# A change to a kernel

A Trainium2 kernel in Tile. Each change is traced through the code before it is run; then its result is given, and at the end why.

## The inputs

From the reference program:

~~~python
kernel_name = 'mk_conv_preact_d2_conv_nchw16_601811'
def setup_inputs(seed: int = 0):
    np.random.seed(seed)
    _w = jnp.asarray
    def _rec_inputs():
        import jax
        import jax.numpy as jnp
        _gk = jax.random.key(seed)
        x = -0.0003929 + 0.9999 * jax.random.normal(jax.random.fold_in(_gk, 1), (16, 16, 256, 256), jnp.float32)
        return x
    x = _rec_inputs()
    def _L0_conv_setup():
        import jax, jax.numpy as jnp
        import numpy as np
        K_SIZE = 3
        PAD = K_SIZE // 2
        def _diag_L(n, k):
            half = k // 2
            d = np.zeros(n, dtype=np.float32)
            d[:half] = 1.0
            d[n - half:] = 1.0
            if 2 * half < k:
                d[half] = 1.0
            return d
        def _circular_pad(w, H, W, k, p):
            w = jnp.roll(jnp.pad(jnp.flip(w, -1), ((0, 0), (0, 0), (0, 0), (0, W - k))), -p, axis=-1)
            w = jnp.roll(jnp.pad(jnp.flip(w, -2), ((0, 0), (0, 0), (0, H - k), (0, 0))), -p, axis=-2)
            return w
        key = jax.random.key(seed)
        kx, kw = jax.random.split(key)
        x = jax.random.normal(kx, (16, 16, 256, 256), dtype=jnp.float32)
        weight = jax.random.normal(kw, (16, 16, 3, 3), dtype=jnp.float32) * (2.0 / (16 * 9)) ** 0.5
        return {'x': x, 'weight': weight}
    _L0_conv_all = _L0_conv_setup()
    _L0_conv_in = {k: v for k, v in _L0_conv_all.items() if k in ('weight', )}
    del _L0_conv_all
    def _L1_conv_setup():
        import jax, jax.numpy as jnp
        import numpy as np
        TWO_PI = 2.0 * np.pi
        def _fftfreq(n, d):
            k = (jnp.arange(n) + n // 2) % n - n // 2
            return k.astype(jnp.float32) / (n * d)
        key = jax.random.key(seed)
        ks = jax.random.split(key, 7)
        B, Cin, Cout, Ny, Nx, M1, M2 = (16, 16, 16, 256, 256, 4, 4)
        scale = 1.0 / (Cin * Cout)
        def crand(k, shape):
            kr, ki = jax.random.split(k)
            return (scale * jax.random.uniform(kr, shape) + 1j * scale * jax.random.uniform(ki, shape)).astype(jnp.complex64)
        x = jax.random.normal(ks[0], (B, Cin, Ny, Nx), dtype=jnp.float32)
        ty = jnp.arange(Ny, dtype=jnp.float32).reshape(1, Ny)
        tx = jnp.arange(Nx, dtype=jnp.float32).reshape(1, Nx)
        weights_pole1 = crand(ks[1], (Cin, Cout, M1))
        weights_pole2 = crand(ks[2], (Cin, Cout, M2))
        weights_residue = crand(ks[3], (Cin, Cout, M1, M2))
        return {'x': x, 'ty': ty, 'tx': tx, 'weights_pole1': weights_pole1, 'weights_pole2': weights_pole2, 'weights_residue': weights_residue}
    _L1_conv_all = _L1_conv_setup()
    _L1_conv_in = {k: v for k, v in _L1_conv_all.items() if k in ('ty', 'tx', 'weights_pole1', 'weights_pole2', 'weights_residue', )}
    del _L1_conv_all
    return {
        "x": x,
        "L0_conv_weight": _L0_conv_in["weight"],
        "L1_conv_ty": _L1_conv_in["ty"],
        "L1_conv_tx": _L1_conv_in["tx"],
        "L1_conv_weights_pole1": _L1_conv_in["weights_pole1"],
        "L1_conv_weights_pole2": _L1_conv_in["weights_pole2"],
        "L1_conv_weights_residue": _L1_conv_in["weights_residue"],
    }
~~~

## The kernel

This version passes the check below. Parts that the changes do not touch are left out, as marked.

~~~python
from contextlib import ExitStack
import numpy as np
import concourse.bass as bass
import concourse.tile as tile
from concourse import mybir
from concourse._compat import with_exitstack
FP = mybir.dt.float32
AF = mybir.ActivationFunctionType
ALU = mybir.AluOpType
AX = mybir.AxisListType
PSUM = bass.MemoryType.PSUM
DRAM = bass.MemoryType.DRAM
B = 16
C = 16
N = 256
P = 128
PI = float(np.pi)
@with_exitstack
def conv_then_laplace_kernel(ctx: ExitStack, tc: tile.TileContext, a: dict, out: bass.AP):
    nc = tc.nc
    x = a["x"]
    cp = ctx.enter_context(tc.tile_pool(name="const", bufs=1))
    dp = ctx.enter_context(tc.tile_pool(name="scratch", bufs=1, space=DRAM))
    def load_consts():
        for t, src in later_loads:
            nc.sync.dma_start(out=t, in_=src)
    later_loads = []
    def const(name, shape):
        t = cp.tile(shape, FP, name=name, tag=name)
        later_loads.append((t, a[name]))
        return t
    cols = const("cols", [P, 24])
    kmask = const("kmask", [P, C])
    fold2 = const("fold2", [P, 2, 64])
    o2 = cp.tile([P, B, 2, 16], FP, name="o2", tag="o2")
    proj = cp.tile([P, 2, B, 16, 2], FP, name="proj", tag="proj")
    jmat = cp.tile([P, 3, P], FP, name="jmat", tag="jmat")
    def pitched(name, rows, row, *split):
        t = dp.tile([P, rows * (row + 256) + 1024], FP, name=name, tag=name)
        t = t[:, 0 : rows * (row + 256)].rearrange("p (r n) -> p r n", r=rows)[:, :, 0:row]
        return t.rearrange("p r (i j n) -> p r i j n", i=split[0], j=split[1]) if split else t
    vD = []
    for b in range(B // 4):
        t = dp.tile([P, C, 8 * N + 256], FP, name=f"vD{b}", tag=f"vD{b}")
        vD.append(t[:, :, 0 : 8 * N].rearrange("p c (b h x) -> p c b h x", b=4, h=2))
    aD = pitched("aD", 2 * C, N * B)
    yD = pitched("yD", 2 * C, N * B, 4, 4)
    cD = dp.tile([P, 4, 8, N], FP, name="cD", tag="cD")
    hD = dp.tile([7, 2, 16, C * C * 4], FP, name="hD", tag="hD")
    eD = [dp.tile([n, P, C, 2, P], FP, name=f"eD{n}", tag=f"eD{n}") for n in (2, 1)]
    def omega(o, k, d):
        nc.vector.tensor_scalar(o, k, d, 2.0 * PI, ALU.mult, ALU.mult)
    step = cp.tile([P, 2, 2], FP, name="step", tag="step")
    rd = cp.tile([P, 2], FP, name="rd", tag="rd")
    later_loads.append((step[:, 0], a["ty"][:, 0:2].to_broadcast([P, 2])))
    later_loads.append((step[:, 1], a["tx"][:, 0:2].to_broadcast([P, 2])))
    def inverse_steps():
        nc.vector.tensor_tensor(rd, step[:, :, 1], step[:, :, 0], ALU.subtract)
        nc.vector.tensor_scalar(rd, rd, float(N), None, ALU.mult)
        nc.vector.reciprocal(rd, rd)
    ptab = ExitStack()
    tp = ptab.enter_context(tc.tile_pool(name="tables", bufs=1))
    vmr = tp.tile([P, 2, B, C], FP, name="vmr", tag="vmr")
    tabE = tp.tile([P, C + 1, P], FP, name="tabE", tag="tabE")
    tabO = tp.tile([P, C + 1, P], FP, name="tabO", tag="tabO")
    hB = tp.tile([P, 2, C, P], FP, name="hB", tag="hB")
    coef = [tp.tile([P, C, 4, 4, 2], FP, name=f"coef{j}", tag=f"coef{j}") for j in range(2)]
    later_loads.append((tabE[:, 0], a["trig"][:, 0]))
    later_loads.append((tabO[:, C], a["trig"][:, 1]))
    p1 = ExitStack()
    wp = p1.enter_context(tc.tile_pool(name="conv_w", bufs=1))
    xp = p1.enter_context(tc.tile_pool(name="xt", bufs=5))
    vp = p1.enter_context(tc.tile_pool(name="v_pair", bufs=3))
    fp = p1.enter_context(tc.tile_pool(name="v_far", bufs=2))
    jp = p1.enter_context(tc.tile_pool(name="junk", bufs=1))
    sp = p1.enter_context(tc.tile_pool(name="stats", bufs=2))
    sw = p1.enter_context(tc.tile_pool(name="setup", bufs=1))
    pc = p1.enter_context(tc.tile_pool(name="p_conv", bufs=6, space=PSUM))
    pst = p1.enter_context(tc.tile_pool(name="p_stat", bufs=1, space=PSUM))
    psu = p1.enter_context(tc.tile_pool(name="p_setup", bufs=1, space=PSUM))
    p1.enter_context(tc.manual_schedule())
    PARTS = range(0, 19, 2)
    def load_part(t, b, h, i, j):
        nc.sync.dma_start(
            out=t[:, i:j].rearrange("p (n r) x -> p n (r x)", r=2),
            in_=x[b][:, 8 * h + i // 2 : 8 * h + j // 2, 0 : 2 * (N + 2)],
        )
    def load_x(b, h):
        t = xp.tile([P, 18, N + 2], FP, name="xt", tag="xt")
        for i, j in zip(PARTS, PARTS[1:]):
            load_part(t, b, h, i, j)
        return t
    halves = {0: [load_x(0, 0), load_x(0, 1)]}
    def load1(name, shape, pool=wp):
        t = pool.tile(shape, FP, name=name, tag=name)
        nc.sync.dma_start(out=t, in_=a[name])
        return t
    wband = load1("wband", [P, 2, 3, 32], tp)
    imask = load1("imask", [P, 2, 3, 32], tp)
    g128 = load1("g128", [P, P], tp)
    m16 = load1("m16", [P, C], tp)
    pick = load1("pick", [P, P])
    own = m16[:, 0:C:2]
    load_consts()
    halves[1] = [load_x(1, h) for h in range(2)]
    nc.sync.dma_start(out=jmat, in_=a["jmat"])
    ones = tp.tile([P, P], FP, name="ones", tag="ones")
    nc.vector.memset(ones, 1.0)
    tiny = wp.tile([P, 8], FP, name="tiny", tag="tiny")
    nc.vector.memset(tiny, 1e-5)
    wsum = wp.tile([P, 2, 4, 32], FP, name="wsum", tag="xe")[:, 0]
    taps = wp.tile([P, 8], FP, name="taps", tag="taps")
    def sum_taps():
        nc.vector.tensor_reduce(wsum[:, 0], wband.rearrange("p h t m -> p m (h t)"), AX.X, ALU.add)
        nc.vector.tensor_scalar(wsum[:, 0], wsum[:, 0], 0.25, None, ALU.mult)
        for c in range(1, 4):
            nc.vector.tensor_copy(wsum[:, c], wsum[:, 0])
        ps = pst.tile([P, 512], FP, name="ps_stat", tag="ps_stat")
        nc.tensor.matmul(
            ps[:, 0:8], lhsT=wsum.rearrange("p c m -> p (c m)"), rhs=own, start=True, stop=True
        )
        nc.vector.tensor_scalar(taps, ps[:, 0:8], 16.0, None, ALU.mult)
    def newton(sd, var, tmp):
        st3 = nc.vector.scalar_tensor_tensor
        nc.vector.reciprocal(tmp, sd)
        st3(tmp, tmp, 0.5, var, ALU.mult, ALU.mult)
        st3(sd, sd, 0.5, tmp, ALU.mult, ALU.add)
    def x_stats(b):
        st = sp.tile([P, C, 6], FP, name="xst", tag="xst")
        def moments(j):
            r0 = 1 + 2 * (j % 8)
            nc.vector.bn_stats(st[:, j, :], halves[b][j // 8][:, r0 : r0 + 2, 1 : N + 1])
        for j in range(8):
            yield 36 - j, lambda: moments(j)
        for j in range(8, C):
            yield 25 - j // 2, lambda: moments(j)
        q = sp.tile([P, 80], FP, name="xq", tag="xq")
        both, sm, ss, var, sd, tmp, rs, nb = (
            q[:, 0:2], q[:, 2:18], *(q[:, 18 + 8 * j : 26 + 8 * j] for j in range(6))
        )
        mu = sm[:, 0:8]
        r, bias = q[:, 74:75], q[:, 75:76]
        each = wp.tile([P, 2, P], FP, name="xe", tag="xe")
        st3 = nc.vector.scalar_tensor_tensor
        def gather():
            nc.vector.bn_aggr(both, st)
            for j in range(2):
                st3(each[:, j], pick, both[:, j : j + 1], pick, ALU.mult, ALU.mult)
        yield 16, gather
        ps = []
        def spread():
            ps.append(pst.tile([P, 512], FP, name="ps_stat", tag="ps_stat"))
            nc.tensor.matmul(
                ps[0][:, 0:N],
                lhsT=ones,
                rhs=each.rearrange("p s k -> p (s k)"),
                start=True,
                stop=True,
            )
        yield 13, spread
        def variances():
            z = ps[0][:, 0:N].rearrange("p (s g m) -> p s g m", s=2, g=8)
            d, dd = (each[:, j].rearrange("p (g m) -> p g m", g=8) for j in range(2))
            nc.vector.tensor_reduce(sm.rearrange("p (s g) -> p s g", s=2), z, AX.X, ALU.add)
            total = mu.unsqueeze(2).to_broadcast([P, 8, 16])
            st3(d, total, -1 / 16, z[:, 0], ALU.mult, ALU.add)
            st3(dd, d, 1.0, d, ALU.mult, ALU.mult)
            nc.vector.tensor_reduce(ss, dd, AX.X, ALU.add)
            st3(ss, ss, 1.0, sm[:, 8:16], ALU.mult, ALU.add)
            st3(var, ss, 1 / 16, tiny, ALU.mult, ALU.add)
        yield 11, variances
        yield 8, lambda: nc.scalar.activation(sd, var, AF.Sqrt)
        wc = sp.tile([P, 2, 3, 32], FP, name="wc", tag="wc")
        def conv_weights():
            newton(sd, var, tmp)
            nc.vector.reciprocal(rs, sd)
            st3(tmp, rs, 16.0, own, ALU.mult, ALU.mult, accum_out=r)
            st3(
                wc.rearrange("p h t m -> p (h t m)"),
                wband.rearrange("p h t m -> p (h t m)"),
                r,
                imask.rearrange("p h t m -> p (h t m)"),
                ALU.mult,
                ALU.add,
            )
            st3(nb, mu, -1 / 16, rs, ALU.mult, ALU.mult)
            st3(tmp, nb, 1.0, taps, ALU.mult, ALU.mult, accum_out=bias)
            st3(tmp, mu, -1.0, own, ALU.mult, ALU.mult, accum_out=shift[:, b : b + 1])
            st3(shift2[:, b : b + 1], shift[:, b : b + 1], 1.0, shift[:, b : b + 1], ALU.mult, ALU.add)
            ready[b] = wc, bias
        yield 6, conv_weights
    sums = tp.tile([P, B, 12], FP, name="sums", tag="sums")
    shift = tp.tile([P, B], FP, name="shift", tag="shift")
    shift2 = tp.tile([P, B], FP, name="shift2", tag="shift2")
    def mirror(g, b, u, pair, hi):
        both, lo = pair[:, :, :, 0], pair[:, :, :, 1]
        nc.vector.scalar_tensor_tensor(
            both, lo, 1.0, hi, ALU.mult, ALU.add, accum_out=sums[:, b, u : u + 1]
        )
        nc.gpsimd.tensor_tensor(lo, lo, hi, ALU.subtract)
        folded.extend((g + 7 + k, b, u, pair, *divmod(k, 2)) for k in range(4))
        squared.append((g + 5, lambda: square(both, 4 + 2 * u, b, bias=shift2[:, b : b + 1])))
        squared.append((g + 7, lambda: square(lo, 5 + 2 * u, b)))
    def square(t, col, b, **by):
        junk = jp.tile([P, 4, N], FP, name="junk", tag="junk")
        nc.scalar.activation(
            junk,
            t.rearrange("p r j x -> p (r j) x"),
            AF.Square,
            accum_out=sums[:, b, col : col + 1],
            **by,
        )
    def conv(g):
        for c in range(4):
            for r in range(4):
                at = g if r < 2 else g - 3
                if not 0 <= at < 24 * B:
                    continue
                b, u, n = at // 24, at // 6 % 4, at % 6
                phase, tap = n // 3, n % 3
                if n == 0 and c == 0:
                    acc[r] = pc.tile([P, 2, N], FP, name="ps_conv", tag="ps_conv")
                q = 8 * (u % 2) + c + phase + (r < 2)
                rows = slice(32 * r, 32 * r + 32)
                nc.tensor.matmul(
                    acc[r][32 * c : 32 * c + 32],
                    lhsT=ready[b][0][rows, phase, tap],
                    rhs=halves[b][u // 2][rows, q : q + 5 : 4, 2 - tap : 2 - tap + N],
                    start=n == 0,
                    stop=n == 5,
                )
        for r in (0, 1) if g % 6 == 5 else (2, 3) if g % 6 == 2 else ():
            at = g if r < 2 else g - 3
            if not 0 <= at < 24 * B:
                continue
            b, u = at // 24, at // 6 % 4
            if r == 0:
                pair = vp.tile([P, 2, 2, 2, N], FP, name="pair", tag="pair")
                acc["v", 0] = pair, pair[:, :, :, 1]
            elif r == 2:
                far = fp.tile([P, 2, 2, N], FP, name="far", tag="far")
                acc["v", 1] = far, far
            to = acc["v", r // 2][1]
            nc.scalar.activation(to[:, r % 2], acc[r], AF.Identity, bias=ready[b][1])
            if r == 3:
                later.append((g + 2, lambda g=g, b=b, u=u, pair=acc["v", 0][0], hi=to: mirror(g, b, u, pair, hi)))
        while later and (later[0][0] <= g or g >= 24 * B + 2):
            later.pop(0)[1]()
        while squared and (squared[0][0] <= g or g >= 24 * B + 2):
            squared.pop(0)[1]()
        while folded and (folded[0][0] <= g or g >= 24 * B + 2):
            _, b, u, pair, r, t = folded.pop(0)
# ... lines 253 to 257 left out
    vs = tp.tile([P, 5, B], FP, name="vs", tag="vs")
    vrhs = tp.tile([P, 2, B, C], FP, name="vrhs", tag="vrhs")
    def v_stats(b0, b1, bank):
# ... lines 261 to 275 left out
        ps = bank()[:, 0:nb]
        nc.tensor.matmul(ps, lhsT=g128, rhs=mean, start=True, stop=True)
        yield
        nc.vector.tensor_copy(mu, ps)
# ... lines 280 to 292 left out
        ps = bank()[:, 0 : 2 * nb * C]
# ... lines 294 to 308 left out
    def make_poles():
        pz = sw.tile([P, 6 * 32, 16], FP, name="s_pz", tag="s_h")
# ... lines 311 to 315 left out
        top = sw.tile([P, 2], FP, name="s_top", tag="s_top")
# ... lines 317 to 344 left out
    def make_hat(side):
        hatT = wp.tile([P, 6 * N], FP, name="hatT", tag="hatT")
        hatT = hatT[:, 0 : 2 * N].rearrange("p (j e t) -> p j e t", j=2, e=2)
        nc.sync.dma_start(out=hatT, in_=a[f"hatT{side}"])
        om = sw.tile([P, 3], FP, name="s_kcol", tag="s_kcol")
# ... lines 350 to 353 left out
        for half in range(2):
            five = sw.tile([P, 6, n], FP, name="s_h", tag="s_h")
            pr, npi, m, sq, nb = tiles = [five[:, j] for j in range(5)]
            g, b2 = (sw.tile([P, n], FP, name=t, tag=t) for t in ("s_den0", "s_den1"))
# ... lines 358 to 398 left out
            for eo in range(2):
                hv = to[eo].rearrange("p i (m r) -> p i m r", r=2)[:, 8 * half : 8 * half + 8]
                for ri, parts in enumerate(((pr, sq), (npi, nb))):
                    def mm(ps, eo=eo, parts=parts):
                        for j, src in enumerate(parts):
                            nc.tensor.matmul(
                                ps, lhsT=hatT[:, j, eo], rhs=src, start=j == 0, stop=j == 1
                            )
                    def evict(ps, o=hv[:, :, :, ri]):
                        nc.scalar.copy(o, ps.rearrange("p (i m) -> p i m", i=8))
                    jobs.append((mm, evict, left))
            while left[0]:
                yield
    def make_coef():
        rs = sw.tile([P, C, 4, 2], FP, name="s_rs", tag="s_rs")
        nc.sync.dma_start(out=rs, in_=a["res_kq"])
        yield
        yield
        u = sw.tile([P, 4, C, 4], FP, name="s_u", tag="s_u")
        m0, m1 = cols[:, 0:1], cols[:, 1:2]
        rr, ri = rs[:, :, :, 0], rs[:, :, :, 1]
        nc.vector.tensor_scalar(u[:, 0], rr, m0, None, ALU.mult)
        nc.vector.tensor_scalar(u[:, 1], ri, m0, None, ALU.mult)
        nc.vector.tensor_scalar(u[:, 2], ri, m1, None, ALU.mult)
        nc.vector.tensor_scalar(u[:, 3], rr, m1, None, ALU.mult)
        nc.vector.tensor_tensor(u[:, 0], u[:, 0], u[:, 2], ALU.subtract)
        nc.vector.tensor_tensor(u[:, 1], u[:, 1], u[:, 3], ALU.add)
        nc.vector.tensor_scalar(u[:, 2], u[:, 1], -1.0, None, ALU.mult)
        for k in range(4):
            mk = cols[:, 12 + k : 13 + k]
            for part, s, src in ((0, 0, 0), (0, 1, 2), (1, 0, 1), (1, 1, 0)):
                nc.vector.tensor_scalar(coef[part][:, :, k, :, s], u[:, src], mk, None, ALU.mult)
        yield
    def make_c():
        space = wp.tile([P, 6 * N], FP, name="s_space", tag="hatT")
        om = space[:, 0:N]
        rk = space[:, N : N + 128].rearrange("p (k q r) -> p k q r", k=C, q=4)
        pk = space[:, N + 128 : N + 160].rearrange("p (k r) -> p k r", k=C)
        t1 = space[:, N + 160 : N + 224].rearrange("p (k q) -> p k q", k=C)
        z = space[:, 2 * N : 2 * N + 64].rearrange("p (j k) -> p j k", j=4)
        rc = space[:, 3 * N : 4 * N].rearrange("p (s k q r) -> p s k q r", s=2, k=C, q=4)
        nc.sync.dma_start(out=pk, in_=a["pole1_ip"])
        nc.sync.dma_start(out=rk, in_=a["res_ip"])
        nc.sync.dma_start(out=om, in_=a["kslot"].to_broadcast([P, N]))
        yield
        yield
        omega(om, om, rd[:, 0:1])
        npi, pr2, s0, tmp = (z[:, j] for j in range(4))
        m0, m1 = cols[:, 0:1], cols[:, 1:2]
        rr, ri = rk[:, :, :, 0], rk[:, :, :, 1]
        nc.vector.tensor_scalar(t1, ri, m1, 0.5, ALU.mult, ALU.mult)
        nc.vector.tensor_scalar(rc[:, 0, :, :, 0], rr, m0, 0.5, ALU.mult, ALU.mult)
        nc.vector.tensor_tensor(rc[:, 0, :, :, 0], rc[:, 0, :, :, 0], t1, ALU.subtract)
        nc.vector.tensor_scalar(t1, rr, m1, 0.5, ALU.mult, ALU.mult)
        nc.vector.tensor_scalar(rc[:, 0, :, :, 1], ri, m0, 0.5, ALU.mult, ALU.mult)
        nc.vector.tensor_tensor(rc[:, 0, :, :, 1], rc[:, 0, :, :, 1], t1, ALU.add)
        nc.vector.tensor_copy(rc[:, 1, :, :, 0], rc[:, 0, :, :, 0])
        nc.vector.tensor_scalar(rc[:, 1, :, :, 1], rc[:, 0, :, :, 1], -1.0, None, ALU.mult)
        nm1 = sw.tile([P, 1], FP, name="s_nm1", tag="s_nm1")
        nc.vector.tensor_scalar(nm1, m1, -1.0, None, ALU.mult)
        nc.vector.tensor_scalar(npi, pk[:, :, 1], -1.0, None, ALU.mult)
        nc.vector.tensor_tensor(pr2, pk[:, :, 0], pk[:, :, 0], ALU.mult)
        nc.vector.tensor_scalar(s0, pk[:, :, 0], m0, -1.0, ALU.mult, ALU.mult)
        nc.vector.tensor_scalar(tmp, npi, nm1, None, ALU.mult)
        nc.vector.tensor_tensor(s0, s0, tmp, ALU.add)
        yield
        yield
        left = []
        parts = sw.tile([P, 6, 2 * N], FP, name="s_parts", tag="s_h")
        for k0 in range(0, C, 2):
            while len(left) > 1 and left[-2][0]:
                yield
            at = k0 // 2 % 2
            den = sw.tile([P, 2, N], FP, name="s_cden", tag=f"s_den{at}")
            num = parts[:, at].rearrange("p (j n) -> p j n", j=2)
            for j in range(2):
                k = k0 + j
                nc.gpsimd.tensor_scalar(den[:, j], om, npi[:, k : k + 1], None, ALU.add)
                nc.gpsimd.tensor_tensor(den[:, j], den[:, j], den[:, j], ALU.mult)
                nc.gpsimd.tensor_scalar(den[:, j], den[:, j], pr2[:, k : k + 1], None, ALU.add)
                nc.gpsimd.tensor_scalar(num[:, j], om, nm1, s0[:, k : k + 1], ALU.mult, ALU.add)
                yield
                yield
            yield
            nc.vector.reciprocal(den[:, 0], den[:, 0])
            w = parts[:, 2 + at].rearrange(
                "p (o a s i m) -> p o a s i m", o=2, a=4, s=2, i=4
            )
            for odd in range(2):
                for st in range(2):
                    nc.gpsimd.tensor_tensor(
                        w[:, odd, :, st],
                        kmask.rearrange("p (a b) -> p a b", a=4)
                        .unsqueeze(3)
                        .to_broadcast([P, 4, 4, 8]),
                        rc[:, st, k0 + odd]
                        .rearrange("p a b -> p (a b)")
                        .unsqueeze(1)
                        .unsqueeze(1)
                        .to_broadcast([P, 4, 4, 8]),
                        ALU.mult,
                    )
            yield
            yield
            nc.vector.reciprocal(den[:, 1], den[:, 1])
            yield
            yield
            nc.gpsimd.tensor_tensor(num, num, den, ALU.mult)
            yield
            yield
            while left and left[-1][0]:
                yield
            left.append([2])
            c4 = parts[:, 4:6].rearrange("p a (i n) -> p (a i) n", i=2)
            for i0 in range(0, 4, 2):
                def mm(ps, i0=i0, num=num, w=w):
                    ps = ps.rearrange("p (i n) -> p i n", i=2)
                    for ii in range(2):
                        for odd in range(2):
                            halves_of = num[:, odd].rearrange("p (h n) -> p h n", h=2)
                            for st in range(2):
                                at = 64 * odd + 32 * st
                                nc.tensor.matmul(
                                    ps[at : at + 32, ii].rearrange("p (h n) -> p h n", h=2),
                                    lhsT=w[:, odd, i0 + ii, st].rearrange("p i m -> p (i m)"),
                                    rhs=halves_of[:, ::-1] if st else halves_of,
                                    start=True,
                                    stop=True,
                                )
                def evict(ps, i0=i0, c4=c4, k0=k0):
                    c = c4[:, i0 : i0 + 2]
                    ps = ps.rearrange("p (i n) -> p i n", i=2)
                    nc.scalar.copy(c, ps)
                    for odd in range(2):
                        rows = slice(64 * odd + 32, 64 * odd + 64)
                        nc.scalar.copy(c[rows, :, 0:N:P], ps[rows, :, P::-P])
                    if i0:
                        nc.sync.dma_start(out=cD[:, :, k0 // 2], in_=c4)
                jobs.append((mm, evict, left[-1]))
        while left[-1][0]:
            yield
    def chain(*gens):
        for gen in gens:
            yield from gen
    ready, acc, later, folded, squared, jobs = {}, {}, [], [], [], []
    for j, (_, piece) in enumerate(x_stats(0)):
        if j == 8:
            sum_taps()
        if j == 15:
            inverse_steps()
        piece()
    at_step = {}
    for b in range(1, B):
        at_step.setdefault(max(0, 24 * b - 38), []).append((b, x_stats(b)))
    going = []
    tables = chain(make_coef(), make_poles(), make_hat(0), make_hat(1), make_c())
    evicted = []
    def run_jobs(g, banks):
        for bank in banks:
            if jobs:
                mm, evict, left = jobs.pop(0)
                ps = bank.tile([P, 512], FP, name="ps_setup", tag=tags[bank])
                mm(ps)
                evicted.append((g + 1, lambda ps=ps, evict=evict: evict(ps), left))
        while evicted and evicted[0][0] <= g:
            _, evict, left = evicted.pop(0)
            evict()
            left[0] -= 1
    tags = {psu: "ps_setup", pst: "ps_stat"}
    slots = {11: (psu,), 3: (psu, pst), 19: (psu, pst)}
    early = v_stats(0, B - 4, lambda: pst.tile([P, 512], FP, name="ps_stat", tag="ps_stat"))
    for g in range(24 * B + 3):
        conv(g)
        past = g - 24 * (B - 4)
        if past in (12, 17, 20, 25, 28, 31):
            next(early, None)
        b, n = divmod(g, 24)
        if b + 2 < B and n % 12 > 2:
            h, k = n // 12, n % 12 - 3
            if k == 0:
                halves.setdefault(b + 2, []).append(
                    xp.tile([P, 18, N + 2], FP, name="xt", tag="xt")
                )
            load_part(halves[b + 2][h], b + 2, h, PARTS[k], PARTS[k + 1])
        for b, gen in at_step.get(g, ()):
            going.append([b, gen, next(gen)])
        for it in list(going):
            while it[2] is not None and g >= 24 * it[0] - it[2][0]:
                it[2][1]()
                it[2] = next(it[1], None)
            if it[2] is None:
                going.remove(it)
        run_jobs(g, (psu,) if n in slots and 12 <= past <= 31 else slots.get(n, ()))
        next(tables, None)
    for g in range(24 * B + 3, 48 * B):
        run_jobs(g, (psu, pst))
        if next(tables, "end") == "end" and not jobs and not evicted:
            break
    p1.close()
    p1 = ExitStack()
    def pool(stage, name, bufs=1, **kw):
        return stage.enter_context(tc.tile_pool(name=name, bufs=bufs, reuse_waits="tile", **kw))
    sp = pool(p1, "fold_y", 3)
    f1 = pool(p1, "fold_1")
    fp = pool(p1, "fold_2", 2)
    lp = pool(p1, "lines", 2)
    a0 = pool(p1, "spec_even")
    kp = pool(p1, "between")
    a1 = pool(p1, "spec_odd")
    kpp = pool(p1, "sines", 3)
    prp = pool(p1, "prod", 2)
    bp = pool(p1, "b_const")
    u0 = pool(p1, "u0")
    pa = pool(p1, "p_y", 3, space=PSUM)
    px = pool(p1, "p_x", 4, space=PSUM)
    pd = pool(p1, "p_d", space=PSUM)
    p1.enter_context(tc.manual_schedule())
    kp.tile([P, 1024], FP, name="between", tag="between")
    sgn = bp.tile([P, 2], FP, name="sgn", tag="sgn")
    m, n = cols[:, 16:17], cols[:, 17:18]
    def load_v(i, b0, eng=nc.sync):
        s = sp.tile([P, 4, 2, N], FP, name="s", tag="s")
        for j in range(0, 4, 2):
            eng.dma_start(out=s[:, j : j + 2], in_=vD[b0 // 4][:, i, j : j + 2])
        return s.rearrange("p b h x -> p h b x")
    def fold(i, b0, s):
        vf = f1.tile([P, 2, 2, 4, P], FP, name="vf", tag="vf")
        lo, hi = s[:, :, :, 0:P], s[:, :, :, N - 1 : P - 1 : -1]
        for j in range(4):
            nc.vector.scalar_tensor_tensor(
                vf[:, 0, 0, j], lo[:, 0, j], vmr[:, 1, b0 + j, i : i + 1], hi[:, 0, j], ALU.add, ALU.add
            )
        nc.vector.tensor_tensor(vf[:, 0, 1], lo[:, 1], hi[:, 1], ALU.add)
        vq = fp.tile([P, 2, 2, 4, 2, 64], FP, name="vq", tag="vq")
        def again(xo, eng):
            lo, hi = vf[:, xo, :, :, 0:64], vf[:, xo, :, :, P - 1 : 63 : -1]
            eng.tensor_tensor(vq[:, xo, :, :, 0], lo, hi, ALU.add)
            eng.tensor_tensor(vq[:, xo, :, :, 1], lo, hi, ALU.subtract)
        again(0, nc.vector)
        nc.vector.tensor_tensor(vf[:, 1], lo, hi, ALU.subtract)
        again(1, nc.gpsimd)
        return vq.rearrange("p e o b h x -> p e o b (h x)")
    def lines(i, b0, vf, t, j):
        for xo in range(2):
            ps = pa.tile([P, 512], FP, name="ps_y", tag="ps_y")
            nc.tensor.matmul(
                ps[:, 0:N],
                lhsT=vf[:, xo, 0, j],
                rhs=tabE[:, 0 : i + 2 : i + 1],
                start=True,
                stop=False,
                skip_group_check=True,
            )
            nc.tensor.matmul(
                ps[:, P : P + N],
                lhsT=vf[:, xo, 1, j],
                rhs=tabO[:, i : C + 1 : C - i],
                start=False,
                stop=True,
                skip_group_check=True,
            )
            nc.scalar.activation(
                t[:, xo, j].rearrange("p l n -> p (l n)"),
                ps[:, 0:384],
                AF.Copy,
                scale=vmr[:, 0, b0 + j, i : i + 1],
            )
    def columns(i, b0, t, spec, psd):
        for kq in range(4):
            rows = slice(32 * kq, 32 * kq + 32)
            for xo in range(2):
                nc.tensor.matmul(
                    psd[rows, b0 : b0 + 4],
                    lhsT=hB[:, xo, i, rows],
                    rhs=t[:, xo, :, 1, rows],
                    start=xo == 0,
                    stop=xo == 1,
                )
        pairs = []
        for j in range(0, 4, 2):
            ps = [px.tile([P, 2, 2, P], FP, name="ps_x", tag="ps_x") for _ in range(2)]
            for h in range(2):
                rows = slice(64 * h, 64 * h + 64)
                for xo in range(2):
# ... lines 683 to 689 left out
                    )
            pairs.append((j, *(z.rearrange("p b t f -> p t f b") for z in ps)))
        lo, hi = slice(0, P), slice(P, N)
        st = nc.vector.scalar_tensor_tensor
        qs = []
        for j, even, odd in pairs:
            q = kpp.tile([P, 2, P, 2], FP, name="q", tag="q")
            nc.scalar.copy(q, odd)
            qs.append(q)
        for (j, even, odd), q in zip(pairs, qs):
            bs = slice(b0 + j, b0 + j + 2)
# ... lines 701 to 703 left out
            st(spec[:, 1, hi, bs], even[:, 1], n, q[:, 0], ALU.mult, ALU.subtract)
        return pairs, qs
    def first_slots(b0, spec, pairs, qs):
        flat = spec.rearrange("p r f b -> p (r f) b")
        for (j, even, odd), q in zip(pairs, qs):
            bs = slice(b0 + j, b0 + j + 2)
            nc.vector.tensor_copy(flat[:, 0:385:384, bs], even[:, :, 0])
            nc.gpsimd.tensor_tensor(
                flat[:, 256:127:-128, bs],
                q[:, :, 0],
                sgn.unsqueeze(2).to_broadcast([P, 2, 2]),
                ALU.mult,
            )
    def project(i, psd):
        for part in range(2):
            cf = coef[part][:, i].rearrange("p k q s -> p (k q s)")
            cf = cf.unsqueeze(1).to_broadcast([P, B, 32])
            ac = proj[:, part].rearrange("p b m s -> p b (m s)")
            if i == 0:
                nc.vector.tensor_tensor(ac, psd, cf, ALU.mult)
            else:
                pr = prp.tile([P, B, 32], FP, name="pr", tag="pr")
                nc.vector.tensor_tensor(pr, psd, cf, ALU.mult)
                nc.gpsimd.tensor_tensor(ac, ac, pr, ALU.add)
# ... lines 728 to 731 left out
    p2k = kp.tile([P, 32, 2], FP, name="p2k", tag="p2k")
    nc.sync.dma_start(out=p2k, in_=a["pole2_k"])
    omg = kp.tile([P, 33, 4], FP, name="kgrp", tag="kgrp")
    nc.sync.dma_start(out=omg, in_=a["kgrp"])
    mcol = kp.tile([P, 11], FP, name="mcol", tag="mcol")
# ... lines 737 to 741 left out
    prU = kp.tile([P, 4, 32], FP, name="prU", tag="prU")
    pims = kp.tile([P, 32], FP, name="pims", tag="pims")
    def first_constants():
        omega(omg, omg, rd[:, 1:2])
        nc.vector.tensor_scalar(pims, p2k[:, :, 1], sset, None, ALU.mult)
        nc.vector.tensor_tensor(prU[:, 0], p2k[:, :, 0], p2k[:, :, 0], ALU.mult)
        nc.vector.tensor_scalar(prU[:, 1], p2k[:, :, 0], m0, -1.0, ALU.mult, ALU.mult)
        nc.vector.tensor_scalar(prU[:, 2], p2k[:, :, 0], m1, -1.0, ALU.mult, ALU.mult)
    def weights(g):
        shape = [P, 32, 4]
        u = up["u" if g else "u0"].tile([P, 4, 32, 4], FP, name="u", tag="u")
# ... lines 753 to 767 left out
        v = up["v"].tile([P, 32, 2, 4], FP, name="v", tag="v")
# ... lines 769 to 772 left out
        wt = wp.tile([P, 4, 8, 32], FP, name="w", tag="w")
        v2 = v.rearrange("p a r s -> p a (r s)")
        w4 = wt.rearrange("p a k (i m) -> p (a k) i m", i=4)
        if g == 0:
            for i in range(4):
                nc.scalar.activation(w4[:, :, i], v2, AF.Copy, scale=m4[:, i : i + 1])
            return wt
        full = [P, 32, 4, 8]
        nc.gpsimd.tensor_tensor(
# ... lines 782 to 785 left out
        )
        return wt
    loaded = {u: load_v(*units[u], nc.sync if u else nc.gpsimd) for u in range(3)}
    vq = fold(*units[0], loaded.pop(0))
    nc.vector.memset(sgn[:, 0:1], -1.0)
    nc.vector.memset(sgn[:, 1:2], 1.0)
    rest = v_stats(B - 4, B, lambda: pa.tile([P, 512], FP, name="ps_y", tag="ps_y"))
    last, first_weights = None, weights(0)
    for u in range(len(units) + 1):
        at = units[u] if u < len(units) else None
        if at is not None:
            now = vq
            t = lp.tile([P, 2, 4, 3, P], FP, name="t", tag="t")
# ... lines 799 to 806 left out
        if last is not None:
            i, b0 = last[:2]
            if b0 == 0:
                spec = (a0, a1)[i % 2].tile([P, 2, N, B], FP, name="spec", tag="spec")
                psd = pd.tile([P, B, 32], FP, name="psd", tag="psd")
# ... lines 812 to 833 left out
    a0 = pool(p2, "abd0")
    wp = pool(p2, "w", 2)
    ep = pool(p2, "exps")
    up["u"] = pool(p2, "u")
    a1 = pool(p2, "abd2")
    zp = pool(p2, "between")
    tp = pool(p2, "ct")
    a2 = pool(p2, "abd3")
    g1 = pool(p2, "sg1")
    pg = pool(p2, "p_s", 4, space=PSUM)
    pm = pool(p2, "p_mix", 4, space=PSUM)
    def new_sg(g):
        return (g0, g1)[g % 2].tile([P, N, 2 * C], FP, name="sg", tag="sg")
    pair = a0.tile([P, 4, 4, 2, 16, B], FP, name="abd01", tag="abd01")
    abd = [pair[:, :, :, j] for j in range(2)] + [
        z.tile([P, 4, 4, 16, B], FP, name=f"abd{j}", tag=f"abd{j}") for j, z in ((2, a1), (3, a2))
    ]
    zp.tile([P, 384], FP, name="between", tag="between")
    ct = tp.tile([P, 4, 8, N], FP, name="ct", tag="ct")
    nc.sync.dma_start(out=ct, in_=cD)
    def next_step(steps, w):
        try:
            next(steps)
        except StopIteration as e:
            return e.value
        return w
    def at_once(steps):
        while True:
            try:
                next(steps)
            except StopIteration as e:
                return e.value
    def sums(n, w):
        ps = [pg.tile([P, 2, N], FP, name="ps_s", tag="ps_s") for _ in range(2)]
        for q in range(2):
            for iq in range(4):
                for odd in range(2):
# ... lines 871 to 877 left out
                    )
        return ps
    swap = [p ^ 4 for p in range(32)]
    def spread(n, *pairs):
        for odd in range(2):
            for to, src in pairs:
                k = 4 * n + 2 * odd
                nc.scalar.activation(to[..., k : k + 2], src[odd], AF.Copy, scale=nsgn)
            for to, src in pairs:
                k = 4 * n + 2 * (1 - odd)
                nc.vector.stream_shuffle(to[..., C + k : C + k + 2], src[1 - odd], swap)
    def first_sums():
# ... lines 890 to 895 left out
        other = up["u"].tile([P, 2, 2 * C], FP, name="other", tag="other")
# ... lines 897 to 911 left out
        for jq in range(2, 4):
            nc.gpsimd.memset(abd[jq], 0.0)
            load(0, jq)
        return sg, w1
    def finish_projections():
        for ro in range(2):
            ps = pm.tile([P, B, 16], FP, name="ps_o", tag="ps_mix")
            nc.tensor.matmul(ps, lhsT=jmat[:, 0], rhs=accs[:, ro], start=True, stop=False)
            nc.tensor.matmul(ps, lhsT=jmat[:, 2 - ro], rhs=accs[:, 1 - ro], start=False, stop=True)
            nc.vector.tensor_copy(o2[:, :, ro], ps)
    def load(g, jq, rows=range(4)):
        if jq == 0:
            return
        for s in rows:
            src = aD[4 * g + s].rearrange("r (c h n) -> r c h n", c=4, h=4)
# ... lines 927 to 935 left out
    def mix(n, sg, yt):
        ps = pm.tile([P, 4, 2, 4, B], FP, name="ps_mix", tag="ps_mix")
# ... lines 938 to 951 left out
        j0 = 4 * (n % 4)
        return yt[:, :, :, j0 : j0 + 4], ps.rearrange("p j o s b -> p o (s b) j")
    def store(g, jq, yt):
        for c in range(4):
            nc.sync.dma_start(
                out=yD[4 * g : 4 * g + 4, :, c, jq].rearrange("s k n -> k s n"),
                in_=yt[32 * c : 32 * c + 32, c % 2].rearrange("p (s b) j -> p s (b j)", s=4),
            )
# ... lines 960 to 962 left out
        at = yD[0]
# ... lines 964 to 975 left out
    def make_exps(which):
        pl = ep.tile([P, C, 2], FP, name="s_pl", tag="s_pl")
        nc.sync.dma_start(out=pl, in_=a[f"pole_e{which + 1}"])
        t = ep.tile([P, N], FP, name="s_t", tag="s_t")
        nc.sync.dma_start(out=t, in_=a[("ty", "tx")[which]].to_broadcast([P, N]))
        sign, phase, turns = (cols[:, 2 + 3 * which + j : 3 + 3 * which + j] for j in range(3))
        pim = ep.tile([P, C], FP, name="s_pim", tag="s_pim")
# ... lines 983 to 985 left out
        for q in range(8):
            th = ep.tile([P, 2, N], FP, name="s_th", tag="s_th")
            rn = ep.tile([P, 2, N], FP, name="s_rn", tag="s_rn")
            tmp = ep.tile([P, 2, N], FP, name="s_tmp", tag="s_tmp")
            ex = ep.tile([P, 2, N], FP, name="s_ex", tag="s_ex")
# ... lines 991 to 1028 left out
    accs = yp.tile([P, 2, B, 16], FP, name="accs", tag="yt")
# ... lines 1030 to 1033 left out
    for g in range(32):
# ... lines 1035 to 1037 left out
        for n in range(4):
            evict = sums(n, w_now) if ahead is not None else []
            yt = yp.tile([P, 2, 4 * B, 16], FP, name="yt", tag="yt")
# ... lines 1041 to 1075 left out
    et = ep.tile([P, C, 2, P], FP, name="et", tag="et")
    turned = eD[0].rearrange("o p k e t -> (o p) k e t")
    inv = kp.tile([P, 5, P], FP, name="inv", tag="inv")
# ... lines 1079 to 1082 left out
    def new_yk(k):
        return [(y0, y1)[k % 2].tile([P, 2, 8, B, 16], FP, name="yk", tag="yk") for _ in range(2)]
    def load_images(yk, b0, rows, eng):
        at = slice(16 * b0, 16 * b0 + 64)
        for r in range(2):
            eng.dma_start(
                out=yk[r][rows].rearrange("p h c b j -> p (h c) (b j)")[:, :, at],
                in_=yD[rows, C * r].rearrange("p c h n -> p (c h) n")[:, :, at],
            )
    def load_tables(k, eng=nc.gpsimd):
        eng.dma_start(out=et[:, k], in_=eD[1][0, :, k])
        ey = eyp.tile([P, 4, 2, P], FP, name="ey", tag="ey")
        for j in range(4):
            eng.dma_start(out=ey[:, j], in_=turned[P - 32 * j : 2 * P - 32 * j, k])
        return ey
    def at(k):
        return k // 4 * 4 + k % 2 * 2 + k // 2 % 2
    def load_quarter(k, n, yk):
        r, h = divmod(n, 2)
        nc.sync.dma_start(
            out=yk[r][:, h].rearrange("p c b j -> p (c b j)"),
            in_=yD[:, C * r + at(k), 2 * h : 2 * h + 2].rearrange("p c h n -> p (c h n)"),
        )
    def load_v(k, b0):
        vl = vp.tile([P, 4, 2, N], FP, name="vl", tag="vl")
        for j in range(0, 4, 2):
            nc.sync.dma_start(out=vl[:, j : j + 2], in_=vD[b0 // 4][:, k, j : j + 2])
        return vl
    def combine(b0, yk, step=4):
        u = up.tile([P, 4, 4, P], FP, name="u", tag="ud")
        for j in range(0, 4, step):
            combine_images(yk, slice(b0 + j, b0 + j + step), u[:, j : j + step])
        return u
    def combine_images(yk, bs, u):
        yr, zr, yi, zi = (yk[r][:, h, :, bs] for r in range(2) for h in range(2))
# ... lines 1118 to 1131 left out
    def transient_x(k, b0):
        ps_h = [pf.tile([P, 2, N], FP, name="ps_h", tag="ps_f")[:, 0] for _ in range(4)]
# ... lines 1134 to 1144 left out
        hs = hsp.tile([P, 4, N], FP, name="hs", tag="hs")
        for j in range(4):
            nc.scalar.copy(hs[:, j], ps_h[j])
        return hs
    def along_x(u):
        ps = pp.tile([P, 4, P], FP, name="ps_p", tag="ps_p")
        for n, (at, tab) in enumerate(((0, cx), (3, sx), (1, nsx), (2, cx))):
            nc.tensor.matmul(ps[:, at], lhsT=u[:, n], rhs=tab, start=True, stop=True)
        pt = hp.tile([P, 2, N], FP, name="pt", tag="pt")
        nc.scalar.copy(pt, ps.rearrange("p (e n) x -> p e (n x)", e=2))
        return pt
    def transient(ey, hs):
        ps = pf.tile([P, 2, N], FP, name="ps_f", tag="ps_f")
        for e in range(2):
            nc.tensor.matmul(
                ps[:, e], lhsT=ey[:, e], rhs=hs, start=e == 0, stop=False, skip_group_check=True
            )
        return ps
    def along_y(ey, hs, pt, r, ps=None):
        if ps is not None:
# ... lines 1165 to 1168 left out
        else:
            ps = pf.tile([P, 2, N], FP, name="ps_f", tag="ps_f")
# ... lines 1171 to 1173 left out
        q = qp.tile([P, 2, P], FP, name="q", tag="q")
# ... lines 1175 to 1177 left out
    def put_out(k, b0, r, vl):
        nc.vector.scalar_tensor_tensor(r, vl, 0.5, r, ALU.mult, ALU.add)
        ol = op.tile([P, 4, 2, N], FP, name="ol", tag="ol")
        nc.vector.tensor_tensor(ol[:, :, 0], r[:, :, 0], r[:, :, 1], ALU.add)
        nc.vector.tensor_tensor(ol[:, :, 1], r[:, :, 0], r[:, :, 1], ALU.subtract)
        for j in range(0, 4, 2):
            nc.sync.dma_start(out=out[k, b0 // 4, :, j : j + 2], in_=ol[:, j : j + 2])
# ... lines 1185 to 1193 left out
    def load_ahead(n):
        nonlocal y_next
        k, quarter = n // 4 + 1, n % 4
        if k < C:
            if quarter == 0:
                y_next = new_yk(k)
            load_quarter(k, quarter, y_next)
# ... lines 1201 to 1203 left out
    for n, (k, b0) in enumerate(units):
# ... lines 1205 to 1217 left out
        r = rp.tile([P, 4, 2, N], FP, name="r", tag="r")
# ... lines 1219 to 1229 left out
def _constants():
# ... lines 1231 to 1297 left out
    same_group = ci[:, None] // 2 == ci[None] // 2
    c["g128"] = same_group / 16.0
    k = np.arange(P)
    c["pick"] = p[:, None] == k % 16 // 2 * 16 + k // 16 * 2 + k % 2
    c["m16"] = (ci[:, None] // 2 == np.arange(C)[None] // 2) / 16.0
    jm = np.zeros((P, 3, P))
    same = p[:, None] // 2 == p[None] // 2
# ... lines 1305 to 1307 left out
    c["jmat"] = jm / (4 * N**2)
    return {n: np.ascontiguousarray(v, dtype=np.float32) for n, v in c.items()}
def _laid_out(x, L0_conv_weight, L1_conv_ty, L1_conv_tx, L1_conv_weights_pole1, L1_conv_weights_pole2, L1_conv_weights_residue):
    g = {"ty": np.asarray(L1_conv_ty), "tx": np.asarray(L1_conv_tx)}
# ... lines 1312 to 1327 left out
    def pairs(z):
        z = np.ascontiguousarray(z)
        return z.view(np.float32).reshape(z.shape + (2,))
    p1, p2, rs = (
        pairs(np.asarray(z))
# ... lines 1333 to 1343 left out
    g["pole_e2"] = np.repeat(p2.transpose(0, 2, 1, 3).reshape(64, C, 2), 2, 0)
    return {n: np.ascontiguousarray(v) for n, v in g.items()}
def kernel(**inputs):
    import concourse.bacc as bacc
# ... lines 1348 to 1350 left out
    for name, v in {**_laid_out(**inputs), **_constants()}.items():
        arrays[f"in_{name}"] = v
        args[name] = nc.dram_tensor(f"in_{name}", v.shape, mybir.dt.from_np(v.dtype), kind="ExternalInput").ap()
    out = nc.dram_tensor("out_y", (C, B // 4, P, 4, 2, N), FP, kind="ExternalOutput").ap()
# ... lines 1355 to 1357 left out
    y = r.results[0]["out_y"].transpose(1, 3, 0, 4, 2, 5).reshape(B, C, 2, P, N)
    return np.concatenate([y[:, :, 0], y[:, :, 1, ::-1]], 2)
~~~

## The check

Each version is built for the chip and then run in the instruction-level simulator with its race detector on. The run must end, and the outputs must be finite and agree with the reference within bounds. A version can fail by a data race, a semaphore race, a deadlock, NaN or inf, wrong values, a read of memory that it has not written, or a refusal by the build. The simulator fills memory that was never written with NaN and refuses most reads of bytes that still belong to an earlier tile. Tile gives a tile its slot at its first write; tiles of one tag take their slots in the order in which the code first writes them, while other ready work may be reordered; a deadlock over slots is found when the kernel is built.

## Change 1, to the kernel above

~~~diff
--- before.py
+++ after.py
@@ -90,17 +90,18 @@
         for i, j in zip(PARTS, PARTS[1:]):
             load_part(t, b, h, i, j)
         return t
-    halves = {0: [load_x(0, 0), load_x(0, 1)]}
+    halves = {0: [load_x(0, 0)]}
     def load1(name, shape, pool=wp):
         t = pool.tile(shape, FP, name=name, tag=name)
         nc.sync.dma_start(out=t, in_=a[name])
         return t
     wband = load1("wband", [P, 2, 3, 32], tp)
     imask = load1("imask", [P, 2, 3, 32], tp)
-    g128 = load1("g128", [P, P], tp)
     m16 = load1("m16", [P, C], tp)
     pick = load1("pick", [P, P])
     own = m16[:, 0:C:2]
+    halves[0].append(load_x(0, 1))
+    g128 = load1("g128", [P, P], tp)
     load_consts()
     halves[1] = [load_x(1, h) for h in range(2)]
     nc.sync.dma_start(out=jmat, in_=a["jmat"])
@@ -115,10 +116,12 @@
         nc.vector.tensor_scalar(wsum[:, 0], wsum[:, 0], 0.25, None, ALU.mult)
         for c in range(1, 4):
             nc.vector.tensor_copy(wsum[:, c], wsum[:, 0])
-        ps = pst.tile([P, 512], FP, name="ps_stat", tag="ps_stat")
+        ps = psu.tile([P, 512], FP, name="ps_setup", tag="ps_setup")
         nc.tensor.matmul(
             ps[:, 0:8], lhsT=wsum.rearrange("p c m -> p (c m)"), rhs=own, start=True, stop=True
         )
+        return ps
+    def scale_taps(ps):
         nc.vector.tensor_scalar(taps, ps[:, 0:8], 16.0, None, ALU.mult)
     def newton(sd, var, tmp):
         st3 = nc.vector.scalar_tensor_tensor
@@ -542,11 +545,12 @@
             yield from gen
     ready, acc, later, folded, squared, jobs = {}, {}, [], [], [], []
     for j, (_, piece) in enumerate(x_stats(0)):
-        if j == 8:
-            sum_taps()
-        if j == 15:
-            inverse_steps()
+        if j == 18:
+            ps_taps = sum_taps()
+        if j == 20:
+            scale_taps(ps_taps)
         piece()
+    inverse_steps()
     at_step = {}
     for b in range(1, B):
         at_step.setdefault(max(0, 24 * b - 38), []).append((b, x_stats(b)))
~~~

### Trace

1. The diff, hunk by hunk.
   - `halves` starts with one tile. `load_x(0, 1)` moves behind `wband`, `imask`, `m16` and `pick`, and `g128` moves behind that. This touches pool `xt` (5 slots), pools `tables` and `conv_w`, and the sync queue.
   - `sum_taps` takes its PSUM tile from `psu` (tag `ps_setup`, 1 slot) instead of `pst` (tag `ps_stat`, 1 slot). It returns `ps`, and the write of `taps` becomes `scale_taps(ps)`.
   - In the loop over `x_stats(0)`, `sum_taps` moves from before piece 8 to before piece 18. `scale_taps` runs before piece 20. `inverse_steps` moves from before piece 15 to after the loop.

2. First hunk: does any read precede a load? `own = m16[:, 0:C:2]` is still formed after `m16`. `halves[0].append(load_x(0, 1))` comes before the loop, so `halves[b][j // 8]` finds index 1 when j is 8 to 15. Tag `xt` is first written in the order (0,0), (0,1), (1,0), (1,1). That is four of five slots, the same order as before. `g128` is first used by `v_stats`, long after. The loads are ordinary DMAs whose completion waits Tile generates. This hunk is closed.

3. The pieces of `x_stats(0)` have to be numbered. `for j in range(8)` yields pieces 0 to 7, and `for j in range(8, C)` yields 8 to 15. Then come `gather` 16, `spread` 17, `variances` 18, the Sqrt activation 19 and `conv_weights` 20. That makes 21 pieces, so `j == 18` and `j == 20` are both reached. The calls fall before `variances` and before `conv_weights`.

4. Does `taps` exist before its reader? `st3(tmp, nb, 1.0, taps, ...)` is in `conv_weights`, piece 20. `scale_taps(ps_taps)` is called just before it and writes all 8 columns from `ps[:, 0:8]`. Both are VectorE work on one tile, so Tile tracks the read after write. The name `ps_taps` is bound at j = 18. This is in order.

5. Is the new PSUM place sound? At j = 18, `spread` has already written `ps[0]` under `ps_stat`, and `variances` still has to read it. A second `ps_stat` tile there would have wanted the single slot of a live tile. `psu` avoids that. `ps_setup` has the shape [P, 512], which is 2 KiB or one bank, and nobody else uses it until `run_jobs` in the main loop. `scale_taps` reads it before then. Its matmul has `start=True`, writes 8 columns on 128 partitions, and VectorE reads one PSUM operand. The bank differs from `ps_stat`, and two live tiles do not share one. No fault lies here.

6. `inverse_steps` writes `rd`, whose readers include `omega(..., rd[:, 0:1])` in the table generators and `rd[:, 1:2]` in `first_constants`. `tables` is only advanced in the `for g` loop, after `inverse_steps()`. `step` was loaded by `load_consts`. That closes the third move.

7. `sum_taps` also has an SBUF operand: `wsum = wp.tile([P, 2, 4, 32], FP, name="wsum", tag="xe")[:, 0]`. Pool `conv_w` has `bufs=1`. In `x_stats`, `each = wp.tile([P, 2, P], FP, name="xe", tag="xe")`. Both are 1024 bytes per partition, and they share the one slot of tag `xe`. In which order are they first written, and is the earlier one finished by then?

8. Before the change:
   - At j = 8, `tensor_reduce(wsum[:, 0], ...)` makes the first write and takes the slot.
   - The matmul with `lhsT=wsum...` is its last accessor.
   - At j = 16, `gather` writes `each[:, j]`, which waits for that matmul. Nothing touches `wsum` again.

   The slot passes once, forwards.

9. After the change:
   - j = 16: `st3(each[:, j], pick, both[:, j : j + 1], pick, ...)` is the first write of the tag, so `each` owns the slot.
   - j = 17: the `spread` matmul reads `each` as `rhs`.
   - j = 18, `sum_taps` first: `nc.vector.tensor_reduce(wsum[:, 0], ...)` is the first write of `wsum`. It needs the slot, so it waits for the release of `each`.
   - j = 18, then `variances`: `d, dd = (each[:, j].rearrange(...) for j in range(2))`. `st3(d, total, ...)` writes `each`, `st3(dd, d, 1.0, d, ...)` reads and writes it, and `tensor_reduce(ss, dd, ...)` reads it. These are accessors of `each` that come after the first write of `wsum`.

   The release of `each` depends on all its accessors, `tensor_reduce(ss, dd, ...)` included.

10. Could the machine still finish? The `wsum` reduction and the `variances` instructions are all `nc.vector`. The code sits after `p1.enter_context(tc.manual_schedule())`, so it is read as keeping the written order on each engine. The Trainium skill's page on PSUM states that the VectorE queue is strict FIFO. The reduction therefore sits ahead of `st3(d, ...)` on that queue while it waits for `tensor_reduce(ss, dd, ...)` behind it. That is a cycle on one queue. No other slot exists for `xe`, and no other engine performs the `variances` work.

11. Might reordering break the cycle? If `variances` could be hoisted before the `wsum` reduction, the tag order `each` then `wsum` would still hold and everything would complete, because `variances` reads nothing from `wsum`. Under ordinary scheduling this escape would exist. The manual schedule in force is what removes it, and its exact behaviour is not among the printed lines. The steps in `conv` such as `later` and `squared`, with hand-set delays, fit a fixed order.

12. Could it be a stale read instead? The slot is not given to `wsum` while `each` has outstanding accessors, so the bytes are not overwritten under `variances`. The fault appears as waiting, and a deadlock over slots is found when the kernel is built.

13. Weighing. The load moves, the PSUM bank, `taps` and `rd` are all sound. The one fault is the single `xe` slot: `wsum` asks for it between `spread` and `variances`, while `each` still has accesses to come on the same in-order engine. The cycle arises on every schedule that keeps the written order. The expected result is a deadlock reported at build time, with a small remainder for a scheduler that lifts `variances` ahead.

Verdict before the run: it deadlocks (chance of passing: 8 in 100).

### Result

The version deadlocked.

~~~text
DeadlockException: Deadlock detected!
Tile wsum_181 (needed by I-212, InstTensorReduce from kernel.py::115) is waiting for a slot of tag 'xe' of pool 'conv_w' (bufs=1); all of that tag's slots are held by xe_206.
If the tiles on a line above must be live at the same time, raise bufs= for their tag or give some of them another tag.
  line 1359, in kernel: with tile.TileContext(nc) as tc:
~~~

## Trying a fix

Steps 9 and 10 found it: `wsum_181` in the message is the tile of `sum_taps`, `I-212` its first `tensor_reduce`, and `xe_206` the tile `each`, which `variances` still uses. The repair must start `wsum` after `variances`; call 19 does so without another slot.

~~~diff
--- before.py
+++ after.py
@@ -546,5 +546,5 @@
     ready, acc, later, folded, squared, jobs = {}, {}, [], [], [], []
     for j, (_, piece) in enumerate(x_stats(0)):
-        if j == 18:
+        if j == 19:
             ps_taps = sum_taps()
         if j == 20:
~~~

Piece 18 now completes every access to `each` before the reduction asks for the `xe` slot, and `conv_weights` never touches `each`. `scale_taps` still runs before piece 20 reads `taps`. The next `each`, of image 1, only waits for the matmul of `wsum`, already issued. No space is added. What remains is a fault in the other moves that the build stop hid, such as the `ps_setup` bank, and none shows in the printed lines. Chance of passing: 93 in 100.

The patched version passed the check.

The pass confirms that 19 frees the slot in time; it was not run on a chip. The patch cures the fault and keeps every move of the change. It gives up only issuing the taps work ahead of `variances`. "The repair must start `wsum` after `variances`" is too strong: a place for `wsum` outside the tag `xe` would also remove the shared slot, where the space allows it. No hunk was tested alone.

## Why change 1 failed

The deciding rule is that a slot passes on only after all accessors of its tile; the message shows `xe_206` still holding the slot. That VectorE takes its queue in strict FIFO order is in the Trainium skill's page on PSUM.

In the original, `sum_taps` ran before piece 8, so the taps matmul, the last access of `wsum`, was written ahead of `gather`, and `gather` had only to wait for it to get the slot.

On a chip. The build stops while the instructions are being ordered, so no program exists and nothing reaches a chip.

The trace in hindsight. The forecast was right. Steps 9 and 10 decided it, and they hold. The recounts hold too: 21 pieces (0 to 20), 2 · 4 · 32 · 4 = 1024 bytes for the tile behind `wsum` and 2 · 128 · 4 = 1024 for `each`. Steps 10 and 11 rested on a reading of `tc.manual_schedule()`, that it keeps the written order on an engine; the deadlock bears it out here, since hoisting `variances` would have freed the slot. The patched version keeps the moved loads, the `psu` bank, the later `scale_taps` and the moved `inverse_steps`, so its pass agrees with steps 2 to 6.

To carry over. When a block is moved under a manual schedule, list every tile it writes, tags included, and check for each tag, whatever its `bufs`, that if all its slots are then held, at least one of the holding tiles has no access left that must come after the moved first write, by the order kept on an engine or by a dependence. A remaining access that can still run while that write waits only delays it.
